# A change to a kernel

A Trainium2 kernel in raw Bass. Each change is traced through the code before it is run; then its result is given, and at the end why.

## The inputs

The reference program's inputs, by name, type and shape:

~~~text
x: float32 [16, 100, 256]
ctx_768: float32 [16, 361, 192]
mask_BxS2_bk0: bool [16, 361]
g_xattn: float32 [4]
g_ffn: float32 [4]
L0_xattn_ln_x_g: float32 [192]
L0_xattn_ln_x_b: float32 [192]
L0_xattn_ln_l_g: float32 [256]
L0_xattn_ln_l_b: float32 [256]
L0_xattn_qn_g: float32 [64]
L0_xattn_kn_g: float32 [64]
L0_xattn_Wq: float32 [256, 256]
L0_xattn_Wkv: float32 [512, 192]
L0_xattn_Wlkv: float32 [512, 256]
L0_xattn_Wo: float32 [256, 256]
L0_xattn_bo: float32 [256]
L0_ffn_router_w: float32 [256, 8]
L0_ffn_router_b: float32 [8]
L0_ffn_w1: float32 [8, 256, 2048]
L0_ffn_b1: float32 [8, 2048]
L0_ffn_w2: float32 [8, 1024, 256]
L0_ffn_b2: float32 [8, 256]
L1_xattn_Wq: float32 [256, 512]
L1_xattn_Wk: float32 [192, 512]
L1_xattn_Wv: float32 [192, 512]
L1_xattn_Wo: float32 [512, 256]
L1_xattn_bo: float32 [256]
L1_ffn_Ws1: float32 [256, 128]
L1_ffn_Ws2: float32 [128, 256]
L1_ffn_W1: float32 [8, 256, 128]
L1_ffn_W2: float32 [8, 128, 256]
L1_ffn_Wr: float32 [256, 8]
L2_xattn_Wq: float32 [256, 256]
L2_xattn_Wk: float32 [256, 192]
L2_xattn_Wv: float32 [256, 192]
L2_xattn_Wo: float32 [256, 256]
L2_xattn_bo: float32 [256]
L2_ffn_gate_w: float32 [8, 256]
L2_ffn_weight: float32 [8, 256, 256]
L3_xattn_ln1_g: float32 [256]
L3_xattn_ln1_b: float32 [256]
L3_xattn_ln2_g: float32 [192]
L3_xattn_ln2_b: float32 [192]
L3_xattn_Wq: float32 [256, 256]
L3_xattn_bq: float32 [256]
L3_xattn_Wk: float32 [192, 256]
L3_xattn_bk: float32 [256]
L3_xattn_Wv: float32 [192, 256]
L3_xattn_bv: float32 [256]
L3_xattn_Wo: float32 [256, 256]
L3_xattn_bo: float32 [256]
L3_ffn_slot_init: float32 [64, 256]
L3_ffn_w1: float32 [512, 128]
L3_ffn_b1: float32 [128]
L3_ffn_w2: float32 [128, 64]
L3_ffn_b2: float32 [64]
L3_ffn_tau: float32 [1]
L3_ffn_Wih: float32 [768, 256]
L3_ffn_Whh: float32 [768, 256]
L3_ffn_bih: float32 [768]
L3_ffn_bhh: float32 [768]
L3_ffn_wq: float32 [256, 64]
L3_ffn_bq: float32 [64]
L3_ffn_wk: float32 [256, 64]
L3_ffn_bk: float32 [64]
L3_ffn_wv: float32 [256, 256]
L3_ffn_bv: float32 [256]
L3_ffn_ln_g: float32 [256]
L3_ffn_ln_b: float32 [256]
L3_ffn_wvp: float32 [256, 256]
L3_ffn_bvp: float32 [256]
L3_ffn_wo: float32 [256, 256]
L3_ffn_bo: float32 [256]
~~~

## The kernel

This version passes the check below. Parts that the changes do not touch are left out, as marked.

~~~python
from contextlib import ExitStack
import concourse.bass as bass
from concourse import mybir
ALU = mybir.AluOpType
ACT = mybir.ActivationFunctionType
F32 = mybir.dt.float32
U8 = mybir.dt.uint8
U32 = mybir.dt.uint32
I32 = mybir.dt.int32
AXX = mybir.AxisListType.X
B, T, D = 16, 100, 256
NC, DC = 361, 192
# ... lines 13 to 29 left out
EARLY = (2, 1, 1, 3)
STEPS = tuple(sum(len(g) for g in gs) for gs in GROUPS)
NORMS = (2, 1, 1, 2)
MAXES = (2, 1, 1, 1)
E0, HID0 = 8, 1024
TILES0 = (B * T - E0) // P + E0
STEPS0 = -(-B * T // P)
E1, HID1 = 8, 128
E2 = 8
NS, TOPS, DQ = 64, 8, 64
BY_CHUNK = (4, 3, 0, 1, 2)
SQUARES_AT = (0, 3, 6, 11, 15)
BUILT = (0, 1, 2, 3, 4, 5, 6, 7)
PLACED = 29
WORK = 24600
class Named:
    def __init__(self, **by_name):
        self.by_name = by_name
    def __getattr__(self, name):
        return self.by_name[name]
def signals(nc, ctx, phase, names):
    return Named(**{n: ctx.enter_context(nc.semaphore(f"{phase}_{n}")) for n in names.split()})
class Signal:
    def __init__(self, sem, before):
        self.sem, self.before = sem, before
def raised_by_attention(L):
    H, own_ctx = HEADS[L], L in (0, 3)
    per_batch = {"ln_ctx": 10 * own_ctx, "rstd_ctx": own_ctx, "ln_x": 4 * NORMS[L], "rstd_x": NORMS[L],
                 "proj": STEPS[L], "copied": STEPS[L], "mask_row": L == 0, "qk_rms": 4 * 5 * (L == 0), "rqk": 5 * (L == 0),
                 "scores": H, "maxed": MAXES[L] * H, "exped": H, "probs_turned": H, "probs_copied": H, "pv": H,
                 "o_scaled": 2, "o_turned": 1, "o_copied": 1, "valued": L == 3, "v_copied": L == 3, "out": 1, "resid": 2}
# ... lines 61 to 66 stand in the diff
    eng.wait_ge(signal.sem, signal.before + count)
def apart(eng):
    eng.nop(nofuse=True)
def wait_count(eng, sem, count):
    if isinstance(count, int) and count <= 0:
        return
    eng.wait_ge(sem, count)
def pipelined(eng, prepare, attend, finish, n=B):
    prepare(0, 0)
    attend(0, 0, True)
    attend(1, 1, True)
    with eng.Fori(1, n // 2 - 1) as i:
        attend(2 * i, 0, True)
        attend(2 * i + 1, 1, True)
    attend(n - 2, 0, True)
    attend(n - 1, 1, False)
    finish(n - 1, 1)
def in_turn(eng, one, n=B):
    one(0, 0)
    one(1, 1)
    with eng.Fori(1, n // 2) as i:
        one(2 * i, 0)
        one(2 * i + 1, 1)
def flamingo_kernel(nc, a, out, last_phase=99):
    ctx = ExitStack()
    with ctx:
        def sb(name, shape, dt=F32):
            return ctx.enter_context(nc.sbuf_tensor(name, shape, dt))
        def ps(name, shape):
            return ctx.enter_context(nc.psum_tensor(name, shape, F32))
        X = sb("X", [P, B, D])
# ... lines 98 to 100 left out
        work = sb("work", [P, WORK])
# ... lines 102 to 163 left out
        ew1 = resident(3, "F1_Wr", 2)
        up1 = resident(3, "F1_up", 2)
        down1 = resident(3, "F1_down", 1 + E1)
        ew2 = resident(5, "F2_gateT", 2)
# ... lines 168 to 182 left out
        mx0 = signals(nc, ctx, "routed", "ln_x rstd_x x_turned x_copied logits route "
                      "xr_copied ranks places zeroed scattered rows_in0 rows_in1 w1_in0 w1_in1 w2_in0 w2_in1 rows_turned rows_copied value gate sigmoid hidden out "
                      "y_copied y_stored0 y_stored1 gathered resid")
        mx1 = signals(nc, ctx, "squared", "ln_x rstd_x x_turned x_copied logits route exped ones hidden relu squared masked "
                      "h_turned h_copied out resid")
        mx2 = signals(nc, ctx, "linear", "ln_x rstd_x x_turned x_copied logits route exped out combined resid")
        mx3 = signals(nc, ctx, "slots", "w_in consts const_sums ln_x rstd_x x_turned x_copied hidden gelu logits picked "
# ... lines 190 to 192 left out
                      "out resid")
# ... lines 194 to 313 left out
        def _(sp):
# ... lines 315 to 364 left out
            def routed_experts():
# ... lines 366 to 370 left out
                def load(i, j):
                    e = sp.value_load(TXI[0:1, bass.ds(i, 1)], min_val=0, max_val=E0 - 1)
                    one = bass.ds(e, 1)
                    wait_count(sp, s.hidden, 8 * (i - 1))
# ... lines 375 to 380 left out
                    if isinstance(i, int) and i == 0:
# ... lines 382 to 503 left out
        def _(act):
# ... lines 505 to 509 left out
            def attention(L):
# ... lines 511 to 597 left out
                def prepare(t, j):
                    for n in range(STEPS[L]):
                        step(t, j, n)
                def attend(t, j, more):
                    started = not (isinstance(t, int) and t == 0)
                    if L == 3:
                        if started:
                            o_copy(t - 1, 1 - j)
                        if more:
                            step(t + 1, 1 - j, 0)
                        exp(t, j, 0)
                        if started:
                            v_copy(t - 1, 1 - j)
                    else:
                        exp(t, j, 0)
                        exp(t, j, 1)
                        if started:
                            o_copy(t - 1, 1 - j)
                    for h in range(H):
                        for n in GROUPS[L][h]:
                            if more and not (L == 3 and n == 0):
                                step(t + 1, 1 - j, n)
                        if h + 2 < H:
                            exp(t, j, h + 2)
# ... lines 622 to 625 left out
                pipelined(act, prepare, attend, finish)
                end(act)
            def x_copy(s, t, j):
                act.wait_ge(s.x_turned, t + 1)
                nc.scalar.copy(FXT[j][:, :, :], bank[0][:, 0:2 * T].rearrange("p (c t) -> p c t", c=2)
                               ).then_inc(s.x_copied, 1)
            def exp_difference(s, n_route, t, j):
                act.wait_ge(s.route, n_route * t + 4)
                nc.scalar.activation(ED[j][0:T, 1:2], ED[j][0:T, 0:1], ACT.Exp).then_inc(s.exped, 1)
            def routed_experts():
                s = mx0
                begin(act, 1)
                act.wait_ge(loaded[1], 16 * n_loads[1])
                in_turn(act, lambda t, j: x_copy(s, t, j))
                def rows_copy(i, j):
                    act.wait_ge(s.rows_turned, i + 1)
                    nc.scalar.copy(TT[j][:, :, :], bank[0][:, 0:2 * P].rearrange("p (c t) -> p c t", c=2)
                                   ).then_inc(s.rows_copied, 1)
                def tile(i, j, more):
                    for f in range(HID0 // P):
                        n = 8 * i + f
                        act.wait_ge(s.gate, n + 1)
                        wait_count(act, s.hidden, n - 1)
                        nc.scalar.activation(SG[f % 2][:, :], bank[2 + f % 2][:, 0:P], ACT.Sigmoid,
                                             bias=B1[j][:, 8 + f:9 + f]).then_inc(s.sigmoid, 1)
                    if more:
                        rows_copy(i + 1, 1 - j)
                pipelined(act, rows_copy, tile, lambda i, j: None, TILES0)
                end(act)
            def squared_experts():
                s = mx1
                begin(act, 3)
                def hidden(t, j, g):
                    act.wait_ge(s.hidden, 3 * t + g + 1)
                    nc.scalar.activation(RL[g][0:T, :], bank[2 + g][0:T, 0:3 * HID1], ACT.Relu).then_inc(s.relu, 1)
# ... lines 661 to 682 stand in the diff
                begin(act, 7)
                act.wait_ge(s.w_in, 16 * len(slot_loads))
                def prepare(t, j):
                    x_copy(s, t, j)
                def attend(t, j, more):
                    act.wait_ge(s.hidden, t + 1)
                    if isinstance(t, int) and t == 0:
                        act.wait_ge(s.consts, 9)
                    nc.scalar.activation(HG[j][:, :], bank[1 + j][:, 0:T], ACT.Gelu, bias=Sb1[:, 0:1]).then_inc(s.gelu, 1)
                    if more:
                        prepare(t + 1, 1 - j)
                pipelined(act, prepare, attend, lambda t, j: None)
                def weights(u, k):
                    w = pair[k]
                    for m in range(2):
                        ins = nc.scalar.activation(w.AL[0:T, m, :], ML[0:T, bass.ds(2 * u + m, 1), :], ACT.Exp,
                                                   accum_out=w.AS[0:T, m:m + 1])
                    ins.then_inc(s.exped, 1)
                def pooled(u, k):
                    act.wait_ge(s.pooled_turned, u + 1)
                    nc.scalar.copy(pair[k].SUT[:, :, :], bank[4 * k][:, 0:2 * P].rearrange("p (c n) -> p c n", c=2)
                                   ).then_inc(s.pooled_copied, 1)
                def rz_tanh(u, k):
                    act.wait_ge(s.rz_in, 2 * u + 1)
                    nc.scalar.activation(pair[k].RZ[:, :], pair[k].RZ[:, :], ACT.Tanh, scale=0.5).then_inc(s.rz_tanh, 1)
                def n_tanh(u, k):
                    act.wait_ge(s.rz_done, 3 * (u + 1))
                    nc.scalar.activation(pair[k].NN[:, :], pair[k].NN[:, :], ACT.Tanh).then_inc(s.n_tanh, 1)
                def slots_copy(u, k):
                    act.wait_ge(s.s_turned, u + 1)
                    nc.scalar.copy(pair[k].ST[:, :, :], bank[4 * k][:, 0:2 * P].rearrange("p (c n) -> p c n", c=2)
# ... lines 714 to 748 left out
        def _(dve):
            dve.wait_ge(start.gates_done, 1)
            dve.wait_ge(start.x_loaded, 16)
            def attention(L):
# ... lines 753 to 867 left out
                def residual(t, j):
                    wait_for(dve, s.out, t + 1)
                    nc.vector.tensor_tensor(RO[0:T, :], R_bank[0:T, 0:D], bo[L][0:T, :], ALU.add).then_inc(s.resid.sem, 1)
                    wait_for(dve, s.resid, 2 * t + 1)
                    xt = X[0:T, bass.ds(t, 1), :].rearrange("p o d -> p (o d)")
                    nc.vector.scalar_tensor_tensor(xt, RO[0:T, :], gates[0:T, L:L + 1], xt, ALU.mult, ALU.add
                                                   ).then_inc(s.resid.sem, 1)
                def norms(t, j):
                    if L in (0, 3):
                        ln_ctx_stats(t, j)
                    ln_x(t, j, 0)
                    if L == 0 or (L == 3 and isinstance(t, int) and t == 0):
                        ln_ctx_norm(t, j)
                    ln_x_norm(t, j, 0)
                    if NORMS[L] == 2:
                        ln_x(t, j, 1)
                        ln_x_norm(t, j, 1)
                def rms_1(t, j):
                    rms(t, j, 0)
                    rms(t, j, 1)
                def rms_2(t, j):
                    rms(t, j, 2)
                    rms_scale(t, j, 0)
                    rms_scale(t, j, 1)
                    rms(t, j, 3)
                    rms_scale(t, j, 2)
                    rms(t, j, 4)
                    rms_scale(t, j, 3)
                def rms_3(t, j):
                    rms_scale(t, j, 4)
                rms_parts = (rms_1, rms_2, rms_3)
                def prepare(t, j):
                    norms(0, 0)
                    norms(1, 1)
                    if L == 0:
                        mask_row(0, 0)
                        mask_row(1, 1)
# ... lines 905 to 911 stand in the diff
                    if L == 3 and more:
                        wait_for(dve, s.pv, t)
                        ln_ctx_norm(t + 1, 1 - j)
                    if two_more:
                        norms(t + 2, j)
                    for h in range(H):
                        probs_copy(t, j, h)
                        if h + 2 < H:
                            maximum(t, j, h + 2)
                        if h == 0 and not (isinstance(t, int) and t == 0):
                            residual(t - 1, 1 - j)
                        if L == 0 and more and h < 3:
                            rms_parts[h](t + 1, 1 - j)
                    if L == 0 and two_more:
                        mask_row(t + 2, j)
                    o_scale(t, j)
                pipelined(dve, prepare, attend, residual)
                end(dve)
            def x_stats(s):
                for t in range(B):
                    nc.vector.bn_stats(Fst6[0:T, t, :], X[0:T, t, :]).then_inc(s.ln_x, 1)
                dve.wait_ge(s.ln_x, B)
                for t in range(B):
                    nc.vector.bn_aggr(Fmv[0:T, t, :], Fst6[0:T, t, :]).then_inc(s.ln_x, 1)
                dve.wait_ge(s.ln_x, 2 * B)
                nc.vector.tensor_scalar(Frs[0:T, :], Fmv[0:T, :, 1], LN_EPS, None, ALU.add).then_inc(s.ln_x, 1)
                dve.wait_ge(s.rstd_x, 1)
            def x_norm(s, t, j):
                wait_count(dve, s.x_turned, t - 1)
                nc.vector.tensor_scalar(FX[j][0:T, :], X[0:T, bass.ds(t, 1), :].rearrange("p o d -> p (o d)"),
                                        Fmv[0:T, bass.ds(t, 1), 0:1].rearrange("p o n -> p (o n)"),
                                        Frs[0:T, bass.ds(t, 1)], ALU.subtract, ALU.mult).then_inc(s.ln_x, 1)
            def choose(s, n, t, j, bias=None):
                b = n * t
                dve.wait_ge(s.logits, t + 1)
                if bias is None:
                    nc.vector.tensor_copy(LG[j][0:T, :], bank[1][0:T, 0:8]).then_inc(s.route, 1)
                else:
                    nc.vector.tensor_tensor(LG[j][0:T, :], bank[1][0:T, 0:8], bias[0:T, :], ALU.add).then_inc(s.route, 1)
                dve.wait_ge(s.route, b + 1)
                apart(dve)
                nc.vector.max(V8[j][0:T, :], LG[j][0:T, :]).then_inc(s.route, 1)
                dve.wait_ge(s.route, b + 2)
                apart(dve)
                nc.vector.max_index(I8[j][0:T, :], V8[j][0:T, :], LG[j][0:T, :]).then_inc(s.route, 1)
                nc.vector.tensor_tensor(ED[j][0:T, 0:1], V8[j][0:T, 1:2], V8[j][0:T, 0:1], ALU.subtract).then_inc(s.route, 1)
                dve.wait_ge(s.route, b + 3)
                nc.vector.tensor_copy(IF[j][0:T, :], I8[j][0:T, 0:2]).then_inc(s.route, 1)
# ... lines 960 to 965 left out
            def routed_experts():
# ... lines 967 to 970 left out
                def prepare(t, j):
                    x_norm(s, t, j)
                    dve.wait_ge(s.ln_x, 2 * B + 1 + t + 1)
                    nc.vector.tensor_copy(XR0[0:T, bass.ds(t, 1), :].rearrange("p o d -> p (o d)"), FX[j][0:T, :]
                                          ).then_inc(s.xr_copied, 1)
                def attend(t, j, more):
                    if more:
                        prepare(t + 1, 1 - j)
                    dve.wait_ge(s.logits, t + 1)
                    nc.vector.tensor_tensor(LGA[0:T, bass.ds(t, 1), :].rearrange("p o e -> p (o e)"), bank[1][0:T, 0:E0],
                                            eb0[0:T, :], ALU.add).then_inc(s.route, 1)
                pipelined(dve, prepare, attend, lambda t, j: None)
# ... lines 983 to 1037 left out
                dve.wait_ge(s.places, 25)
                nc.vector.tensor_copy(TXI[:, :], TX[1][:, :]).then_inc(s.places, 1)
                nc.vector.tensor_tensor(PLACE[0:T, :, :], PLACE[0:T, :, :], OH[0:T, :, :], ALU.mult).then_inc(s.places, 1)
                dve.wait_ge(s.places, 27)
                nc.vector.reduce_sum(PF[0:T, :], PLACE[0:T, :, :], axis=AXX).then_inc(s.places, 1)
                dve.wait_ge(s.places, 28)
                dve.wait_ge(s.xr_copied, B)
                nc.vector.tensor_copy(PI[0:T, :], PF[0:T, :]).then_inc(s.places, 1)
                def tile(i, j):
                    for f in range(HID0 // P):
                        n = 8 * i + f
                        dve.wait_ge(s.value, n + 1)
                        dve.wait_ge(s.sigmoid, n + 1)
                        if f == 0:
                            wait_count(dve, s.out, i)
                        nc.vector.scalar_tensor_tensor(AC[:, f, :], bank[4 + f % 2][:, 0:P], B1[j][:, f:f + 1],
                                                       SG[f % 2][:, :], ALU.add, ALU.mult).then_inc(s.hidden, 1)
                    dve.wait_ge(s.out, i + 1)
                    wait_count(dve, (s.y_stored0, s.y_stored1)[j], 16 * (i // 2))
                    nc.vector.tensor_tensor(YR[j][:, :], bank[6 + j][:, 0:D], B2[j][:, :], ALU.add).then_inc(s.y_copied, 1)
                in_turn(dve, tile, TILES0)
                dve.wait_ge(s.gathered, 16 * B)
                nc.vector.scalar_tensor_tensor(X[0:T, :, :], XR0[0:T, :, :], gates[0:T, 4:5], X[0:T, :, :], ALU.mult, ALU.add
                                               ).then_inc(s.resid, 1)
                end(dve)
            def squared_experts():
                s = mx1
                begin(dve, 3)
                for j in range(2):
                    nc.vector.memset(WF[j][0:T, 0:1], 1.0).then_inc(s.ones, 1)
                dve.wait_ge(loaded[3], 16 * n_loads[3])
                dve.wait_ge(loaded[1], 16 * n_loads[1])
# ... lines 1070 to 1076 stand in the diff
                    nc.vector.tensor_scalar(WF[j][0:T, 1:9], iota[0:T, :], IF[j][0:T, 0:1], ED[j][0:T, 4:5],
                                            ALU.is_equal, ALU.mult).then_inc(s.route, 1)
                    dve.wait_ge(s.route, 9 * t + 9)
                def mask(t, j, g):
                    dve.wait_ge(s.squared, 3 * t + g + 1)
                    v = SQ[g][0:T, :].rearrange("p (e n) -> p e n", e=3)
                    w = WF[j][0:T, 3 * g:3 * g + 3].rearrange("p (e o) -> p e o", o=1).broadcast_to([T, 3, HID1])
                    nc.vector.tensor_tensor(v, v, w, ALU.mult).then_inc(s.masked, 1)
                def h_copy(t, j, g):
                    dve.wait_ge(s.h_turned, 3 * t + g + 1)
                    nc.vector.tensor_copy(HT[g][:, :, :], bank[5 + (3 * j + g) % 2][:, 0:3 * T].rearrange("p (c t) -> p c t", c=3)
                                          ).then_inc(s.h_copied, 1)
                def residual(t, j):
                    dve.wait_ge(s.out, t + 1)
                    xt = X[0:T, bass.ds(t, 1), :].rearrange("p o d -> p (o d)")
# ... lines 1092 to 1108 stand in the diff
                        mask(t + 1, 1 - j, 1)
                        mask(t + 1, 1 - j, 2)
                pipelined(dve, prepare, attend, lambda t, j: None)
                end(dve)
            def linear_experts():
                s = mx2
                begin(dve, 5)
                dve.wait_ge(loaded[5], 16 * n_loads[5])
# ... lines 1117 to 1123 stand in the diff
                                            ALU.is_equal, ALU.mult).then_inc(s.route, 1)
                    dve.wait_ge(s.route, 11 * t + 8)
                    nc.vector.tensor_scalar(WB[j][0:T, :], iota[0:T, :], IF[j][0:T, 1:2], ED[j][0:T, 4:5],
                                            ALU.is_equal, ALU.mult).then_inc(s.route, 1)
                    dve.wait_ge(s.route, 11 * t + 10)
                    nc.vector.tensor_tensor(WF[j][0:T, 0:8], WF[j][0:T, 0:8], WB[j][0:T, :], ALU.add).then_inc(s.route, 1)
                    dve.wait_ge(s.route, 11 * t + 11)
                def combine(t, j, g):
                    dve.wait_ge(s.out, 4 * t + g + 1)
                    for k in range(2):
                        e = 2 * g + k
                        y, w = bank[2 + g][0:T, k * D:(k + 1) * D], WF[j][0:T, e:e + 1]
                        if e == 0:
                            nc.vector.tensor_scalar(ACC[0:T, :], y, w, None, ALU.mult).then_inc(s.combined, 1)
                        else:
                            dve.wait_ge(s.combined, 8 * t + e)
# ... lines 1140 to 1158 stand in the diff
                s = mx3
                begin(dve, 7)
                x_stats(s)
                for k in range(2):
                    nc.vector.memset(pair[k].ALP[0:T, 0, NS:P], 0.0)
                    nc.vector.memset(pair[k].ALP[0:T, 1, 0:NS], 0.0)
                nc.vector.memset(XS[0:T, :, D:D + 1], 1.0).then_inc(s.consts, 1)
                dve.wait_ge(s.w_in, 16 * len(slot_loads))
                nc.vector.reduce_sum(MEAN[:, :, :].rearrange("p c o -> p (c o)"), SIT[:, :, 0:NS], axis=AXX
                                     ).then_inc(s.consts, 1)
                nc.vector.tensor_scalar(TAU[:, 1:2], TAU[:, 0:1], -1.0, None, ALU.mult).then_inc(s.consts, 1)
                dve.wait_ge(s.consts, 3)
                nc.vector.tensor_scalar(MEAN[:, :, :], MEAN[:, :, :], 1.0 / NS, None, ALU.mult).then_inc(s.consts, 1)
                nc.vector.tensor_tensor(TAU[:, 0:1], TAU[:, 0:1], TAU[:, 1:2], ALU.max).then_inc(s.consts, 1)
                dve.wait_ge(s.consts, 5)
                nc.vector.tensor_scalar(TAU[:, 1:2], TAU[:, 0:1], 0.1, None, ALU.add).then_inc(s.consts, 1)
                dve.wait_ge(s.consts, 6)
                nc.vector.reciprocal(TAU[:, 0:1], TAU[:, 1:2]).then_inc(s.consts, 1)
                dve.wait_ge(s.const_sums, 1)
                nc.vector.tensor_tensor(GH[:, 0:512], bank[4][:, :], Sbhh[:, 0:512], ALU.add).then_inc(s.consts, 1)
                nc.vector.tensor_tensor(Sb1[:, :], bank[6][:, 0:1], Sb1[:, :], ALU.add).then_inc(s.consts, 1)
                dve.wait_ge(s.consts, 9)
                nc.vector.tensor_tensor(GH[:, 512:768], bank[5][:, 0:D], Sbhh[:, 512:768], ALU.add).then_inc(s.consts, 1)
                nc.vector.tensor_tensor(GH[:, 0:512], GH[:, 0:512], Sbih[:, 0:512], ALU.add).then_inc(s.consts, 1)
                dve.wait_ge(s.consts, 11)
                def pick(t, j):
                    b = 8 * t
                    dve.wait_ge(s.ln_x, 2 * B + 1 + t + 1)
                    nc.vector.tensor_copy(XS[0:T, bass.ds(t, 1), 0:D].rearrange("p o d -> p (o d)"), FX[j][0:T, :]
                                          ).then_inc(s.picked, 1)
                    dve.wait_ge(s.logits, t + 1)
# ... lines 1190 to 1208 left out
                def prepare(t, j):
                    x_norm(s, t, j)
                def attend(t, j, more):
                    if more:
                        prepare(t + 1, 1 - j)
                    pick(t, j)
                pipelined(dve, prepare, attend, lambda t, j: None)
# ... lines 1216 to 1294 left out
                def residual(u, k):
                    dve.wait_ge(s.out, u + 1)
                    r = pair[k].RZ[0:T, :].rearrange("p (m d) -> p m d", m=2)
                    nc.vector.tensor_tensor(r, bank[4 * k + 2][0:T, :].rearrange("p (m d) -> p m d", m=2),
                                            Sbo[0:T, :].rearrange("p (o d) -> p o d", o=1).broadcast_to([T, 2, D]), ALU.add
                                            ).then_inc(s.resid, 1)
                    dve.wait_ge(s.resid, 2 * u + 1)
                    xt = X[0:T, bass.ds(2 * u, 2), :]
                    nc.vector.scalar_tensor_tensor(xt, r, gates[0:T, 7:8], xt, ALU.mult, ALU.add).then_inc(s.resid, 1)
# ... lines 1304 to 1315 left out
        def _(pe):
            pe.wait_ge(start.consts, 16)
            def attention(L):
# ... lines 1319 to 1325 left out
                def step(t, j, n):
# ... lines 1327 to 1338 left out
                    def x_turn():
                        wait_for(pe, s.ln_x, 4 * NORMS[L] * (t + 1))
                        src = XN2[j] if NORMS[L] == 2 else XN[j]
                        for c in range(2):
                            ins = tr(dst[:, c * T:(c + 1) * T], src[0:T, c * P:(c + 1) * P], ident[0:T, 0:T])
                        return ins
# ... lines 1345 to 1348 left out
                    if L == 0:
                        if n in (0, 1):
                            ins = ctx_turn(n)
                        elif n == 2:
                            ins = x_turn()
# ... lines 1354 to 1369 left out
                    elif L == 3:
                        if n == 0:
                            ins = x_turn()
# ... lines 1373 to 1386 left out
                    else:
                        if n == 0:
                            ins = x_turn()
# ... lines 1390 to 1442 left out
                def o_turn(t, j):
                    wait_for(pe, s.o_scaled, 2 * (t + 1))
                    wait_for(pe, s.resid, 2 * t)
# ... lines 1446 to 1466 left out
                def prepare(t, j):
                    for n in range(STEPS[L]):
                        step(t, j, n)
                def attend(t, j, more):
                    started = not (isinstance(t, int) and t == 0)
                    scores(t, j, 0)
                    if H > 1:
                        scores(t, j, 1)
                    if started:
                        o_turn(t - 1, 1 - j)
                    for n in range(EARLY[L]):
                        if more:
                            step(t + 1, 1 - j, n)
                        if L == 3 and n == 0 and started:
                            value(t - 1, 1 - j)
                    if L == 3 and started:
                        project(t - 1, 1 - j)
                    probs_turn(t, j, 0)
                    for h in range(H):
                        if h + 2 < H:
                            scores(t, j, h + 2)
                        if h == 0 and L != 3 and started:
                            project(t - 1, 1 - j)
                        if L == 0 and h + 1 < H:
                            probs_turn(t, j, h + 1)
                        for n in GROUPS[L][h]:
                            if more and n >= EARLY[L]:
                                step(t + 1, 1 - j, n)
                        weigh(t, j, h)
                        if L != 0 and h + 1 < H:
                            probs_turn(t, j, h + 1)
# ... lines 1498 to 1502 left out
                pipelined(pe, prepare, attend, finish)
                end(pe)
            def x_turn(s, t, j):
                pe.wait_ge(s.ln_x, 2 * B + 1 + t + 1)
                wait_count(pe, s.x_copied, t)
                for c in range(2):
                    ins = nc.tensor.transpose(bank[0][:, c * T:(c + 1) * T], FX[j][0:T, c * P:(c + 1) * P], ident[0:T, 0:T])
                ins.then_inc(s.x_turned, 1)
            def logits(s, w, n_route, t, j):
                pe.wait_ge(s.x_copied, t + 1)
                wait_count(pe, s.route, n_route * (t - 1) + 1)
                for c in range(2):
                    ins = nc.tensor.matmul(bank[1][0:T, 0:8], FXT[j][:, c, :], w[:, c, :], start=(c == 0), stop=(c == 1))
                ins.then_inc(s.logits, 1)
            def routed_experts():
# ... lines 1518 to 1520 left out
                def attend(t, j, more):
                    pe.wait_ge(s.x_copied, t + 1)
                    if more:
                        x_turn(s, t + 1, 1 - j)
                    logits(s, ew0, 1, t, j)
                pipelined(pe, lambda t, j: x_turn(s, t, j), attend, lambda t, j: None)
# ... lines 1527 to 1538 left out
                def tile(i, j, more):
                    pe.wait_ge(s.rows_copied, i + 1)
                    pe.wait_ge((s.w1_in0, s.w1_in1)[j], 48 * (i // 2 + 1))
                    for f in range(HID0 // P):
                        n = 8 * i + f
                        for half, to, sig, used in ((1, 2, s.gate, s.sigmoid), (0, 4, s.value, s.hidden)):
# ... lines 1545 to 1550 left out
                    if more:
                        rows_turn(i + 1, 1 - j)
                    pe.wait_ge(s.hidden, 8 * (i + 1))
                    wait_count(pe, s.y_copied, i - 1)
                    pe.wait_ge((s.w2_in0, s.w2_in1)[j], 32 * (i // 2 + 1))
                    for f in range(HID0 // P):
                        ins = nc.tensor.matmul(bank[6 + j][:, 0:D], AC[:, f, :], W2[j][:, f, :],
                                               start=(f == 0), stop=(f == HID0 // P - 1))
                    ins.then_inc(s.out, 1)
                pipelined(pe, rows_turn, tile, lambda i, j: None, TILES0)
                end(pe)
            def squared_experts():
                s = mx1
                begin(pe, 3)
                pe.wait_ge(loaded[3], 16 * n_loads[3])
                def hidden(t, j, g):
                    wait_count(pe, s.relu, 3 * (t - 1) + g + 1)
                    for c in range(2):
                        ins = nc.tensor.matmul(bank[2 + g][0:T, 0:3 * HID1], FXT[j][:, c, :],
                                               up1[:, c, 3 * HID1 * g:3 * HID1 * (g + 1)], start=(c == 0), stop=(c == 1))
                    ins.then_inc(s.hidden, 1)
                def turn(t, j, g):
                    pe.wait_ge(s.masked, 3 * t + g + 1)
                    wait_count(pe, s.h_copied, 3 * t + g - 1)
                    for k in range(3):
                        ins = nc.tensor.transpose(bank[5 + (3 * j + g) % 2][:, k * T:(k + 1) * T],
                                                  SQ[g][0:T, k * HID1:(k + 1) * HID1], ident[0:T, 0:T])
                    ins.then_inc(s.h_turned, 1)
                def down(t, j, g):
                    pe.wait_ge(s.h_copied, 3 * t + g + 1)
                    if g == 0:
                        wait_count(pe, s.resid, t)
                    for k in range(3):
                        ins = nc.tensor.matmul(bank[7][0:T, 0:D], HT[g][:, k, :], down1[:, 3 * g + k, :],
                                               start=(g == 0 and k == 0), stop=(g == 2 and k == 2))
# ... lines 1586 to 1605 stand in the diff
                        hidden(t + 1, 1 - j, 1)
                        hidden(t + 1, 1 - j, 2)
                pipelined(pe, prepare, attend, lambda t, j: None)
                end(pe)
            def linear_experts():
                s = mx2
                begin(pe, 5)
                pe.wait_ge(loaded[5], 16 * n_loads[5])
                def experts(t, j, g):
                    wait_count(pe, s.combined, 8 * (t - 1) + 2 * g + 2)
                    for c in range(2):
                        ins = nc.tensor.matmul(bank[2 + g][0:T, :], FXT[j][:, c, :],
                                               lin2[:, c, 2 * g:2 * g + 2, :].rearrange("p e n -> p (e n)"),
# ... lines 1619 to 1633 stand in the diff
                s = mx3
                begin(pe, 7)
                pe.wait_ge(s.w_in, 16 * len(slot_loads))
                mm, tr = nc.tensor.matmul, nc.tensor.transpose
                for c in range(2):
                    mm(bank[4][:, :], SIT[:, c, :], SWhh[:, c, 0:512], start=(c == 0), stop=(c == 1))
                for c in range(2):
                    mm(bank[5][:, 0:D], SIT[:, c, :], SWhh[:, c, 512:768], start=(c == 0), stop=(c == 1))
                pe.wait_ge(s.consts, 4)
                for c in range(2):
                    ins = mm(bank[6][:, 0:1], SW1[:, 2 + c, :], MEAN[:, c, :], start=(c == 0), stop=(c == 1))
                ins.then_inc(s.const_sums, 1)
                def prepare(t, j):
                    x_turn(s, t, j)
                def attend(t, j, more):
                    pe.wait_ge(s.x_copied, t + 1)
                    wait_count(pe, s.gelu, t - 1)
                    for c in range(2):
                        ins = mm(bank[1 + j][:, 0:T], SW1[:, c, :], FXT[j][:, c, :], start=(c == 0), stop=(c == 1))
                    ins.then_inc(s.hidden, 1)
                    if more:
                        prepare(t + 1, 1 - j)
                    pe.wait_ge(s.gelu, t + 1)
                    wait_count(pe, s.picked, 8 * (t - 1) + 2)
                    mm(bank[3][0:T, 0:NS], HG[j][:, :], SW2[:, :], start=True, stop=True).then_inc(s.logits, 1)
                pipelined(pe, prepare, attend, lambda t, j: None)
                def turn(src, k):
                    for c in range(2):
                        ins = tr(bank[4 * k][:, c * P:(c + 1) * P], src[:, c * P:(c + 1) * P], ident[:, :])
                    return ins
                def product(dst, lhs, w, lo, hi):
# ... lines 1665 to 1798 left out
~~~

## The check

Each version is built for the chip and then run in the instruction-level simulator with its race detector on. The run must end, and the outputs must be finite and agree with the reference within bounds. A version can fail by a data race, a semaphore race, a deadlock, NaN or inf, wrong values, a read of memory that it has not written, or a refusal by the build. The simulator fills memory that was never written with NaN and refuses most reads of bytes that still belong to an earlier tile.

## Change 1, to the kernel above

~~~diff
--- before.py
+++ after.py
@@ -61,6 +61,8 @@
     counts = {n: B * int(c) for n, c in per_batch.items()}
     counts.update(ctx_in0=16 * B, ctx_in1=16 * B, mask_in0=8 * B * (L == 0), mask_in1=8 * B * (L == 0), cleared=1)
     return counts
+def two_follow(t, more):
+    return more and not (isinstance(t, int) and t == B - 2)
 def wait_for(eng, signal, count):
     if isinstance(count, int) and count <= 0:
         return
@@ -661,22 +663,34 @@
                     act.wait_ge(s.relu, 3 * t + g + 1)
                     nc.scalar.square(SQ[g][0:T, :], RL[g][0:T, :]).then_inc(s.squared, 1)
                 def prepare(t, j):
-                    x_copy(s, t, j)
-                    exp_difference(s, 9, t, j)
+                    x_copy(s, 0, 0)
+                    x_copy(s, 1, 1)
+                    exp_difference(s, 9, 0, 0)
                     for g in range(3):
-                        hidden(t, j, g)
+                        hidden(0, 0, g)
                 def attend(t, j, more):
                     if more:
-                        prepare(t + 1, 1 - j)
+                        exp_difference(s, 9, t + 1, 1 - j)
+                    if two_follow(t, more):
+                        x_copy(s, t + 2, j)
+                    if more:
+                        for g in range(3):
+                            hidden(t + 1, 1 - j, g)
                 pipelined(act, prepare, attend, lambda t, j: None)
                 end(act)
             def linear_experts():
                 s = mx2
                 begin(act, 5)
                 def prepare(t, j):
-                    x_copy(s, t, j)
-                    exp_difference(s, 11, t, j)
-                in_turn(act, prepare)
+                    x_copy(s, 0, 0)
+                    x_copy(s, 1, 1)
+                    exp_difference(s, 11, 0, 0)
+                def attend(t, j, more):
+                    if more:
+                        exp_difference(s, 11, t + 1, 1 - j)
+                    if two_follow(t, more):
+                        x_copy(s, t + 2, j)
+                pipelined(act, prepare, attend, lambda t, j: None)
                 end(act)
             def slot_mixer():
                 s = mx3
@@ -905,7 +919,7 @@
                         for part in rms_parts:
                             part(0, 0)
                 def attend(t, j, more):
-                    two_more = more and not (isinstance(t, int) and t == B - 2)
+                    two_more = two_follow(t, more)
                     maximum(t, j, 0)
                     if H > 1:
                         maximum(t, j, 1)
@@ -1070,7 +1084,6 @@
                 dve.wait_ge(s.ones, 2)
                 x_stats(s)
                 def route(t, j):
-                    choose(s, 9, t, j)
                     first_weight(s, 9, t, j)
                     nc.vector.tensor_scalar(ED[j][0:T, 4:5], ED[j][0:T, 3:4], 1.0, None, ALU.is_ge).then_inc(s.route, 1)
                     dve.wait_ge(s.route, 9 * t + 8)
@@ -1092,17 +1105,23 @@
                     nc.vector.scalar_tensor_tensor(xt, bank[7][0:T, 0:D], gates[0:T, 5:6], xt, ALU.mult, ALU.add
                                                    ).then_inc(s.resid, 1)
                 def prepare(t, j):
-                    x_norm(s, t, j)
+                    x_norm(s, 0, 0)
+                    x_norm(s, 1, 1)
+                    choose(s, 9, t, j)
                     route(t, j)
                     for g in range(3):
                         mask(t, j, g)
                 def attend(t, j, more):
                     if more:
-                        x_norm(s, t + 1, 1 - j)
-                    for g in range(3):
-                        h_copy(t, j, g)
+                        choose(s, 9, t + 1, 1 - j)
+                    h_copy(t, j, 0)
+                    h_copy(t, j, 1)
+                    if two_follow(t, more):
+                        x_norm(s, t + 2, j)
                     if more:
                         route(t + 1, 1 - j)
+                    h_copy(t, j, 2)
+                    if more:
                         mask(t + 1, 1 - j, 0)
                     residual(t, j)
                     if more:
@@ -1117,7 +1136,6 @@
                 dve.wait_ge(loaded[1], 16 * n_loads[1])
                 x_stats(s)
                 def route(t, j):
-                    choose(s, 11, t, j)
                     first_weight(s, 11, t, j)
                     nc.vector.tensor_tensor(ED[j][0:T, 4:5], ED[j][0:T, 1:2], ED[j][0:T, 3:4], ALU.mult).then_inc(s.route, 1)
                     nc.vector.tensor_scalar(WF[j][0:T, 0:8], iota[0:T, :], IF[j][0:T, 0:1], ED[j][0:T, 3:4],
@@ -1140,19 +1158,23 @@
                             nc.vector.scalar_tensor_tensor(ACC[0:T, :], y, w, ACC[0:T, :], ALU.mult, ALU.add
                                                            ).then_inc(s.combined, 1)
                 def prepare(t, j):
-                    x_norm(s, t, j)
+                    x_norm(s, 0, 0)
+                    x_norm(s, 1, 1)
+                    choose(s, 11, t, j)
                     route(t, j)
                 def attend(t, j, more):
                     if more:
-                        x_norm(s, t + 1, 1 - j)
+                        choose(s, 11, t + 1, 1 - j)
+                    if two_follow(t, more):
+                        x_norm(s, t + 2, j)
                     for g in range(4):
                         combine(t, j, g)
+                        if g == 1 and more:
+                            route(t + 1, 1 - j)
                     dve.wait_ge(s.combined, 8 * (t + 1))
                     xt = X[0:T, bass.ds(t, 1), :].rearrange("p o d -> p (o d)")
                     nc.vector.scalar_tensor_tensor(xt, ACC[0:T, :], gates[0:T, 6:7], xt, ALU.mult, ALU.add
                                                    ).then_inc(s.resid, 1)
-                    if more:
-                        route(t + 1, 1 - j)
                 pipelined(dve, prepare, attend, lambda t, j: None)
                 end(dve)
             def slot_mixer():
@@ -1586,20 +1608,22 @@
                     if g == 2:
                         ins.then_inc(s.out, 1)
                 def prepare(t, j):
-                    x_turn(s, t, j)
+                    x_turn(s, 0, 0)
+                    x_turn(s, 1, 1)
                     logits(s, ew1, 9, t, j)
                     for g in range(3):
                         hidden(t, j, g)
                 def attend(t, j, more):
+                    if more:
+                        logits(s, ew1, 9, t + 1, 1 - j)
                     turn(t, j, 0)
                     turn(t, j, 1)
                     down(t, j, 0)
-                    if more:
-                        x_turn(s, t + 1, 1 - j)
+                    if two_follow(t, more):
+                        x_turn(s, t + 2, j)
                     down(t, j, 1)
                     turn(t, j, 2)
                     if more:
-                        logits(s, ew1, 9, t + 1, 1 - j)
                         hidden(t + 1, 1 - j, 0)
                     down(t, j, 2)
                     if more:
@@ -1619,15 +1643,16 @@
                                                start=(c == 0), stop=(c == 1))
                     ins.then_inc(s.out, 1)
                 def prepare(t, j):
-                    x_turn(s, t, j)
+                    x_turn(s, 0, 0)
+                    x_turn(s, 1, 1)
                     logits(s, ew2, 11, t, j)
                 def attend(t, j, more):
+                    if more:
+                        logits(s, ew2, 11, t + 1, 1 - j)
                     for g in range(4):
                         experts(t, j, g)
-                        if g == 1 and more:
-                            x_turn(s, t + 1, 1 - j)
-                    if more:
-                        logits(s, ew2, 11, t + 1, 1 - j)
+                    if two_follow(t, more):
+                        x_turn(s, t + 2, j)
                 pipelined(pe, prepare, attend, lambda t, j: None)
                 end(pe)
             def slot_mixer():
~~~

### Trace

1. The hunks, in order.
- `two_follow(t, more)`: a new module helper using `B`.
- ACT squared: `prepare` copies tokens 0 and 1 (bank 0 to `FXT[0]`, `FXT[1]`); `attend` does exp(t+1), `x_copy(t+2, j)`, hidden(t+1).
- ACT linear: `in_turn` becomes `pipelined`, of the same form without hidden.
- DVE attention: `two_more` calls the helper.
- DVE squared: `choose` leaves `route`; `x_norm` runs two ahead (`FX[j]`); `h_copy(t, j, 2)` moves behind `route(t+1)`.
- DVE linear: the same split; `route(t+1)` moves between combine groups 1 and 2.
- PE squared and linear: `x_turn` runs two ahead (bank 0); `logits(t+1)` (bank 1) opens `attend`.

2. The helper. `pipelined` calls attend(0), attend(1), the loop for i = 1..6 (t = 2..13), attend(14, True), attend(15, False). `two_follow` is True for 0..13, False at the integer 14 and False at 15. The largest t+2 is 15. Turns and copies number 2 + 14 = 16; exps and chooses number 1 + 15 = 16. In attention the expression is identical. No index leaves the range.

3. `FX[j]`. Can `x_norm(t+2, j)` overwrite a row that PE still transposes? It carries `wait_count(dve, s.x_turned, t - 1)`, which for t+2 is x_turned >= t+1, so `x_turn(t)` is complete. For t = 0 and 1 the counts are -1 and 0, the first use of each buffer. The reader waits `s.ln_x, 2 * B + 1 + t + 1`: 34 for token 0, 35 for token 1, 49 for token 16's place at t = 15 is replaced by 33 + 16 = 49, which is exactly the sixteenth norm. Closed.

4. Bank 0. `x_turn(t+2)` waits x_copied >= t+2, so the copy of t+1 has finished reading. In the prologue `x_turn(1)` waits x_copied >= 1, and ACT gives that without needing anything later. `x_copy(t+2)` waits x_turned >= t+3. Neither a bank conflict nor a lost transpose is possible here.

5. `FXT[j]`. Does `x_copy(t+2, j)` destroy what `logits(t)`, `hidden(t, ...)` or `experts(t, ...)` still reads? In squared, hidden(t) is issued in attend(t-1) and `x_turn(t+2)` in attend(t). In linear, experts(t, 0..3) precede `x_turn(t+2)` in the same attend. The Trainium skill's TensorE page says matmuls start and complete in program order, and a transpose is such a matmul. So x_turned = t+3 implies those readers are done. The removed position of `x_turn` after `g == 1` was a one-ahead turn into the other buffer; the new one had to be behind group 3, and it is.

6. Bank 1 and the route counts. `logits(t+1)` waits x_copied >= t+2 and route >= n*t+1, the LG copy of token t. DVE order is choose(t), route(t), choose(t+1), route(t+1), so the counts stay consecutive: choose gives five, and the printed waits 9t+9 and 11t+11 end each token. `exp_difference` waits n*t+4, after `ED[j][0:T, 0:1]`. Only DVE raises `route`, so no other increment can meet these waits. `first_weight` is left out, but it still follows the same token's choose with no other route increment between.

7. `ED`, `WF`, `IF`. exp(t+1) writes `ED[1-j]`, last used by route(t-1), whose last wait precedes choose(t+1). In linear, route(t+1) writes `WF[1-j]` while combine(t) reads `WF[j]`; combine(t-1), the old reader of `WF[1-j]`, lies earlier on DVE and has waits behind it. In squared, mask(t+1) reads after the 9(t+1)+9 wait. Closed.

8. Squared: `SQ`, `HT`, banks 2 to 7. ACT squares `SQ[g]` for t+1 only after PE `hidden(t+1, g)`, which is still behind `turn(t, j, 2)`; all three turns of t are done. `HT[g]` is rewritten by h_copy(t) after `turn(t, g)`, which follows `down(t-1, j, 2)` on PE. Banks 5 and 6 alternate under `h_copied 3 * t + g - 1`. Bank 7 keeps `resid >= t`.

9. Does squared hang? In attend(0): PE logits(1) needs x_copied 2 (prologue) and route 1. DVE choose(1) follows. ACT exp(1) needs route 13. PE turns (0,0) and (0,1) need masked 1 and 2, from the prologue. DVE copies both, then x_norm(2). PE down(0,0), then x_turn(2) with ln_x 36 and x_copied 2. ACT x_copy(2). DVE route(1) needs exped 2, already reachable. PE down(0,1) needs h_copied 2, turn(0,2) needs h_copied 1, then hidden(1,0). DVE h_copy(0,2) completes; mask(1,0) needs squared 4, from ACT hidden(1,0). PE down(0,2) needs h_copied 3, then out 1 frees residual(0). A middle trip, t = 6, shifts the counts only. At t = 14 the two-ahead parts vanish on all three engines together, and at 15 the remaining steps need only masked 46..48. No cycle.

10. Does linear hang? PE logits(t+1) needs x_copied t+2 from ACT's previous attend. experts(t, g) need `8 * (t - 1) + 2 * g + 2`, the combines of t-1. DVE choose(t+1) needs only that logits, and x_norm(t+2) needs x_turned t+1. route(t+1) needs exped t+2, and ACT is free to give it. ACT x_copy(t+2) then waits for x_turn(t+2), behind experts(t), with nothing waiting backward. At t = 15 only experts, combines and the update of X remain.

11. `ACC` in linear. route(t+1) used to stand between the read of `ACC` into X and the next group-0 write. For t <= 13, choose(t+2) stands there with its own waits. At 14 to 15 nothing does: combine(15, e = 0) waits only on out 61, then writes `ACC`, which the update of token 14 reads on the same engine. Is this a race? It is a write after a read, both on DVE. The Trainium skill calls the VectorE queue strict FIFO; its measured same-engine failure is a read after a write, and it also warns that an op which is not held starts earlier. A later op's streamed writes of the same 256 columns trail the earlier op's reads. The read-after-write cases keep their waits: `8 * t + e` and `8 * (t + 1)`. Values stay right; a strict checker objecting is a small remaining risk.

12. Weighing. The riskiest new access is `x_copy(t+2, j)` into `FXT[j]`, closed by its x_turned >= t+3 wait, with `x_turn(t+2)` placed behind every reader of token t. The tail `ACC` reuse in step 11 is the only access that lost a semaphore, and engine order covers it. No new operand, buffer or shape appears. The forecast is that the version passes.

Verdict before the run: it passes the check (chance of passing: 86 in 100).

### Result

The version failed with a data race.

~~~text
RaceCondition: Single-core race (core 0)
WRITE(work) without proper synchronization with prior op READ(work) which is DVE instruction #2596, but this WRITE is only synchronized with DVE instructions through #2595.
Prior Instruction I-5798 : DVE TensorScalarPtr wait:S[linear_combined]>=120 out=[dt.float32@X_set+3584:[[4096, 100], [1, 256]]] in=[dt.float32@work_set+1154:[[24600, 100], [1, 256]], dt.float32@gates_set+6:[[8, 100], [1, 1]], dt.float32@X_set+3584:[[4096, 100], [1, 256]]] op0=AluOpType.mult reverse0=False op1=AluOpType.add reverse1=False apply_transpose=False is_tensor_scalar_addr=False is_scalar_tensor_tensor=True is_tensor_tensor_scan=False negate_second_output=False  update:S[linear_resid]++1
Current Instruction I-5800 : DVE TensorScalarPtr wait:S[linear_out]>=61 out=[dt.float32@work_set+1154:[[24600, 100], [1, 256]]] in=[dt.float32@bank2_set:[[512, 100], [1, 256]], dt.float32@work_set+1129:[[24600, 100], [1, 1]]] op0=AluOpType.mult reverse0=False op1=AluOpType.bypass reverse1=False apply_transpose=False is_tensor_scalar_addr=False is_scalar_tensor_tensor=False is_tensor_tensor_scan=False negate_second_output=False  update:S[linear_combined]++1
Prior Instruction Traceback:
  File 
~~~

## Trying a fix

Step 11 names it. I-5800, token 15's first `ACC` write, waits only `linear_out` >= 61; I-5798, DVE #2596, token 14's `ACC` read, is unwaited. The repair must order that read's `linear_resid` increment before the write; placed in `combine`, it covers every token without relying on routing waits.

~~~diff
--- before.py
+++ after.py
@@ -1153,4 +1153,5 @@
                         y, w = bank[2 + g][0:T, k * D:(k + 1) * D], WF[j][0:T, e:e + 1]
                         if e == 0:
+                            wait_count(dve, s.resid, t)
                             nc.vector.tensor_scalar(ACC[0:T, :], y, w, None, ALU.mult).then_inc(s.combined, 1)
                         else:
~~~

Each token raises `s.resid` once, so before token t's first write the count t means that token t - 1's read of `ACC` is complete; at token 15 it is 15. Token 0 skips the wait. The increments waited for come earlier on DVE, so no cycle appears. What remains is a fault hidden behind this one, in the last trip or in left-out `end` and `begin` code, which seems unlikely. Chance of passing: 93 in 100.

The patched version passed the check.

The run confirms that the added wait satisfies the check, though the patched version was not run on a chip. The patch cures the fault: it orders the earlier update's completion before the write, and keeps the whole change. It gives up only a possible overlap of those two instructions at token 15; for earlier tokens routing waits already ruled that out. `dve.wait_ge(s.resid, t + 1)` after the update should serve too, but was not run.

## Why change 1 failed

The rule that decides the case is in the message: a DVE write must be synchronized past an earlier DVE read of the same bytes, and queue order does not count.

Before the change, `route(t + 1)` ran after the update, and its waits on later DVE increments covered the read of `ACC`.

Harm on a chip is unclear: the Trainium skill's VectorE page measures a same-engine read-after-write going stale, and this is a write-after-read.

The trace in hindsight. Step 11 reached the exact pair and then underrated it. It rested on FIFO issue and on "A later op's streamed writes of the same 256 columns trail the earlier op's reads", and called an objection by a strict checker "a small remaining risk". The check runs the race detector, which asks for ordering that it can see. Step 12 repeated the mistake with "engine order covers it", while naming `x_copy(t+2, j)` as the riskiest access.

The printed code offered the clue: the update increments `s.resid`, yet no printed DVE wait in the failing version's linear phase used it.

Step 3's phrase about "token 16's place" is garbled: the waits run from 34 at token 0 to 49 at token 15. Its conclusion is unaffected. Step 9's "need only masked 46..48" is too narrow, since `turn` and `down` at token 15 also wait on `s.h_copied`, and `down(15, j, 0)` waits on `s.resid` at 15; this did not cause the failure.

To carry over. When a block with waits is moved off the stretch between a read of a single buffer and its next write on the same VectorE queue, check the last trip, where look-ahead work vanishes, for a wait that covers the read. Under this detector queue order alone does not.
